# A change to a kernel

A Trainium2 kernel in raw Bass. Each change is traced through the code before it is run; then its result is given, and at the end why.

## The inputs

The reference program's inputs, by name, type and shape:

~~~text
x: float32 [16, 128, 256]
ctx_2048: float32 [16, 128, 256]
g_xattn: float32 [2]
g_ffn: float32 [2]
L0_xattn_Wq: float32 [256, 256]
L0_xattn_bq: float32 [256]
L0_xattn_Wkv: float32 [256, 512]
L0_xattn_bkv: float32 [512]
L0_xattn_Wp: float32 [256, 256]
L0_xattn_bp: float32 [256]
L0_ffn_w_norm: float32 [256]
L0_ffn_w_router: float32 [256, 32]
L0_ffn_w_gate: float32 [32, 256, 176]
L0_ffn_w_up: float32 [32, 256, 176]
L0_ffn_w_down: float32 [32, 176, 256]
L0_ffn_sw_gate: float32 [256, 704]
L0_ffn_sw_up: float32 [256, 704]
L0_ffn_sw_down: float32 [704, 256]
L0_ffn_w_shared_gate: float32 [256, 1]
L1_xattn_time_decay: float32 [256]
L1_xattn_time_first: float32 [256]
L1_ffn_gate_w: float32 [256, 8]
L1_ffn_w_gate: float32 [8, 256, 176]
L1_ffn_w_up: float32 [8, 256, 176]
L1_ffn_w_down: float32 [8, 176, 256]
L1_ffn_sw_gate: float32 [256, 352]
L1_ffn_sw_up: float32 [256, 352]
L1_ffn_sw_down: float32 [352, 256]
~~~

## The kernel

This version passes the check below. Parts that the changes do not touch are left out, as marked.

~~~python
from contextlib import ExitStack, contextmanager
import numpy as np
import concourse.bass as bass
from concourse import mybir
ALU = mybir.AluOpType
ACT = mybir.ActivationFunctionType
AX = mybir.AxisListType
F32 = mybir.dt.float32
BF16 = mybir.dt.bfloat16
F16 = mybir.dt.float16
U8 = mybir.dt.uint8
U16 = mybir.dt.uint16
U32 = mybir.dt.uint32
ds = bass.ds
P = 128
# ... lines 16 to 41 left out
    def wait(self, waiter, marks, back=0):
# ... lines 43 to 88 left out
def program(nc, a, out, stop=None):
    x, ctx_in = a["x"], a["ctx_2048"]
    B, T, C = x.shape
# ... lines 92 to 116 left out
    with ExitStack() as whole:
# ... lines 118 to 129 left out
        bank = whole.enter_context(nc.psum_tensor("bank", [P, 8, 512], F32))
# ... lines 131 to 149 left out
        ident_b = sb("ident_b", [P, P], BF16)
# ... lines 151 to 175 left out
        NW0 = len(WID0)
        SLOTS, RING, YRING = 10, 6, 4
        EPAY = [C + i * K0 for i in range(4)]
        late_sems = ("turned_outputs", "outputs_copied", "projections", "projections_added", "group_statistics", "deviations",
                     "rows_normalised", "turned_rows", "rows_copied", "router_products", "logits_copied", "exponents_ready",
                     "router_exponentials", "choices_marked", "places_counted", "places_taken", "destinations_ready", "residuals_ready",
                     "gate_products", "gates_passed", "up_products", "hidden_ready", "shared_answers", "shared_answers_added",
                     "constants_ready", "vector_steps", "scale_logs", "groups_combined")
        sm_ = {n: sem("f0_" + n) for n in late_sems}
        mix_sems = ("pool_steps", "fades_spread", "starts_ready", "numbers_ready", "destinations_ready", "rows_copied", "keys_normalised",
                    "keys_turned", "mixed_ready", "mixed_turned", "rows_normalised", "rows_turned", "exponentials", "mixed_added",
                    "logits_copied", "router_products", "choices_marked", "places_taken", "places_counted", "places_copied", "counts_ready",
# ... lines 188 to 203 left out
        before, every = sb("before", [P, P], BF16), sb("every", [P, P], BF16)
# ... lines 205 to 212 left out
        with ExitStack() as attention:
# ... lines 214 to 225 left out
            with ExitStack() as prepare:
# ... lines 227 to 260 left out
                m_idb = pool([m_id], lambda e: e.tensor_copy(ident_b[:], ident[:]))
# ... lines 262 to 306 left out
                def keep_running(n, b):
                    for i in range(n):
                        mm = nc.tensor.matmul(bank[:, b, :], ident_b[:], ident_b[:].unsqueeze(1).broadcast_to([P, 4, P]), start=True, stop=True)
# ... lines 310 to 350 left out
                def quantise(m_in, banks, premult, sc, rc, y):
# ... lines 352 to 357 left out
                    m_y = dve([m], lambda e: e.tensor_tensor(y, src, rc.unsqueeze(2).broadcast_to([P, G * H, HD]), ALU.mult))
# ... lines 359 to 374 left out
                def quantise_k(g):
# ... lines 376 to 378 left out
                    m = dve([m], lambda e: e.tensor_tensor(heads(y2), heads(y2), sc.unsqueeze(2).broadcast_to([P, G * H, HD]), ALU.mult))
# ... lines 380 to 383 left out
                def turn_back(what, g, m_in, src, put):
                    for k in range(G):
                        view = bank[:, 6 + k % 2, :].bitcast(BF16)
                        m = transposes(m_in + [M.get("bank free %d" % (k % 2))],
                                       [(view[:, p * P:(p + 1) * P], src[:, k, 2 * p:2 * p + 2, :].rearrange("p h d -> p (h d)"))
                                        for p in range(NPAIR)], ident_b[:])
# ... lines 390 to 412 left out
                def turn_values():
                    for c in range(CK):
                        for b in range(2):
                            view = bank[:, 2 * c + b, :].bitcast(BF16)
                            mt = transposes([M["v whole", c], M["v out", NG - 1], M["q read", NG - 1]],
                                            [(view[:, k * P:(k + 1) * P], vint[:, c, (8 * b + k) * P:(8 * b + k + 1) * P]) for k in range(8)], ident_b[:])
# ... lines 419 to 463 left out
            rnorm = sa("rnorm", [P, 2, H])
            LN255 = float(np.log(255.0))
            LEAD, BEHIND, BYTES = 6 * NBLOCK, 4, 4
            unit = [flat(3, 5), flat(5, 7)]
            s_blk, s_max = sem("score_blocks_for_maximum"), sem("maxima_taken")
            s_shift, s_scaled, s_bias = sem("group_maxima_joined"), sem("shifts_scaled"), sem("biases_ready")
            s_unit, s_exp = sem("score_units_ready"), sem("exponentials_finished")
            s_turn = [sem(f"weights_turned_{k}") for k in range(3)]
            s_wide, s_val = sem("weights_widened"), sem("head_values_summed")
            s_ofree, s_rn, s_rnv = sem("tile_outputs_taken"), sem("normalisers_added"), sem("normalisers_inverted")
            def half(n):
                return slice(KB * (n % 2), KB * (n % 2) + KB)
            def last_reduction(block):
                return 2 * (block // 3) + (1 if block % 3 == 2 else 0)
            NRED = last_reduction(NBLK - 1) + 1
            group_of = [(0, 2), (2, 2)] + [(n, 4) for n in range(4, NHEAD, 4)]
            group_end = {last_reduction(NBLOCK * (n0 + k) - 1): (n0, k) for n0, k in group_of}
            group_index = {n: i for i, (n0, k) in enumerate(group_of) for n in range(n0, n0 + k)}
            tile_end = {last_reduction(NBLOCK * (H * (t + 1) + BEHIND + 1) + LEAD): t for t in range(NT)}
            def fill_maxima(pe, block, count):
                for b in range(block, min(block + count, NBLK)):
                    j, k = divmod(b, 3)
                    if j > 0:
                        pe.wait_ge(s_max, 2 * j - 1 if k < 2 else 2 * j)
                    pair, kb, parity = b // (2 * NBLOCK), b % (2 * NBLOCK) // 2, b % 2
                    n = 2 * pair + parity
                    t, h = divmod(n, H)
                    if k == 2:
                        pe.wait_ge(s_q2[t % 2], 32 * (t // 2 + 1))
                        q, rows = query2[:, t % 2, h, :], slice(0, P)
                    else:
                        q, rows = qT_all[half(h), h // 2, t * P:(t + 1) * P], half(h)
                    pe.matmul(bank[:, k, :], q, kT[rows, h // 2, kb * 512:(kb + 1) * 512], start=True, stop=True).then_inc(s_blk, 1)
                return min(block + count, NBLK)
            def fill_unit(pe, u):
                if u >= NUNIT:
                    return u
                n, first = u // 2, u % 2 * 1024
                t, h = divmod(n, H)
                if u % (2 * H) == 0:
                    pe.wait_ge(s_q2[t % 2], 32 * (t // 2 + 1))
                if u >= 2:
                    pe.wait_ge(s_exp, u - 1)
                for v in range(2):
                    mm = pe.matmul(unit[u % 2][:, v * 512:(v + 1) * 512], query2[:, t % 2, h, :],
                                   kT[:, h // 2, first + v * 512:first + (v + 1) * 512], start=True, stop=True)
                mm.then_inc(s_unit, 1)
                return u + 1
            def sum_values(pe, step, count, u):
                for step in range(step, step + count):
                    m, r = divmod(step, NT)
                    t, h = divmod(m, H)
                    if m >= NHEAD or u < NUNIT and m + BEHIND + (2 if h == 0 else 1) > u // 2:
                        return step
                    if r == 0:
                        pe.wait_ge(s_wide, m + 1)
                        if h == 0 and t > 0:
                            pe.wait_ge(s_ofree, t)
                    mm = pe.matmul(bank[:, 7, h * HD:(h + 1) * HD], weight[:, m % 3, r // 2, :, r % 2], v_sb[:, r, h * HD:(h + 1) * HD],
                                   start=(r == 0), stop=(r == NT - 1))
                    if r == NT - 1:
                        mm.then_inc(s_val, 1)
                return step + 1
            def turn_outputs(pe, g, b):
                for c in range(CK):
                    for k in range(G):
                        mm = pe.transpose(bank[:, b + c, k * P:(k + 1) * P], attn[:, g * G + k, c * P:(c + 1) * P], ident[:])
                mm.then_inc(sm_["turned_outputs"], 1)
            def project_half(pe, g, half, b):
                pe.wait_ge(sm_["outputs_copied"], g + 1)
                for k in (2 * half, 2 * half + 1):
                    pe.matmul(bank[:, b, (k % 2) * C:(k % 2 + 1) * C], ones_row[:], bp_row[:], start=True, stop=False)
                    for c in range(CK):
# ... lines 537 to 542 stand in the diff
                    block = fill_maxima(pe, block, 2)
                    u = fill_unit(pe, u)
                    block = fill_maxima(pe, block, 1)
                    step = sum_values(pe, step, 9, u)
                    block = fill_maxima(pe, block, 2)
                    u = fill_unit(pe, u)
                    block = fill_maxima(pe, block, 1)
                    step = sum_values(pe, step, 9, u)
                    u = fill_unit(pe, u)
                    step = sum_values(pe, step, 9, u)
                def unit_and_values():
                    nonlocal u, step
                    u = fill_unit(pe, u)
                    step = sum_values(pe, step, 9, u)
                unit_and_values()
                unit_and_values()
                pe.wait_ge(s_max, NRED)
                turn_outputs(pe, 0, 0)
                unit_and_values()
                project_half(pe, 0, 0, 2)
                unit_and_values()
                project_half(pe, 0, 1, 0)
                unit_and_values()
                pe.wait_ge(sm_["projections_added"], 2)
                turn_outputs(pe, 1, 0)
                unit_and_values()
                project_half(pe, 1, 0, 2)
                unit_and_values()
                project_half(pe, 1, 1, 0)
                unit_and_values()
                pe.wait_ge(sm_["projections_added"], 4)
                turn_outputs(pe, 2, 0)
                unit_and_values()
                project_half(pe, 2, 0, 2)
                unit_and_values()
                project_half(pe, 2, 1, 0)
                while u < NUNIT or step < NT * NHEAD:
                    unit_and_values()
            vector_steps = {"n": 0}
            def step_of(ve, instruction):
                vector_steps["n"] += 1
                return instruction.then_inc(sm_["vector_steps"], 1)
            def settled(ve):
                ve.wait_ge(sm_["vector_steps"], vector_steps["n"])
            def add_projection(ve, g, banks):
                for k in range(G):
                    t = g * G + k
                    if k % 2 == 0:
                        ve.wait_ge(sm_["projections"], 2 * g + k // 2 + 1)
                    m = ve.scalar_tensor_tensor(x_sb[:, t, :], bank[:, banks[k // 2], (k % 2) * C:(k % 2 + 1) * C], tgates[:, 0:1], x_sb[:, t, :],
                                                ALU.mult, ALU.add)
                    if k % 2:
                        m.then_inc(sm_["projections_added"], 1)
                ve.wait_ge(sm_["projections_added"], 2 * (g + 1))
                for t in tiles(g):
                    m = ve.bn_stats(stats[:, t, :], x_sb[:, t, :])
                step_of(ve, m)
                settled(ve)
                for t in tiles(g):
                    m = ve.bn_aggr(mv[:, t, :], stats[:, t, :])
                m.then_inc(sm_["group_statistics"], 1)
            def finish_tile(ve, t):
                ve.wait_ge(s_rn, t + 1)
                ve.reciprocal(rnorm[:, t % 2, :], rnorm[:, t % 2, :]).then_inc(s_rnv, 1)
                ve.wait_ge(s_rnv, t + 1)
                ve.wait_ge(s_val, H * (t + 1))
                ve.tensor_tensor(attn[:, t, :].rearrange("p (h d) -> p h d", h=H),
                                 bank[:, 7, 0:C].rearrange("p (h d) -> p h d", h=H),
                                 rnorm[:, t % 2, :].unsqueeze(2).broadcast_to([P, H, HD]), ALU.mult).then_inc(s_ofree, 1)
            def attention_vector(ve):
                def copy_outputs(g):
                    ve.wait_ge(sm_["turned_outputs"], g + 1)
                    if g >= 2:
# ... lines 616 to 689 left out
        with ExitStack() as ffn:
            sf = buffers(ffn)
            sw = sf("sw", [P, 2 * CK * FS0 + NW0 * C])
            swg = sw[:, 0:CK * FS0].rearrange("p (c n) -> p c n", c=CK)
            swu = sw[:, CK * FS0:2 * CK * FS0].rearrange("p (c n) -> p c n", c=CK)
            swd = sw[:, 2 * CK * FS0:].rearrange("p (c n) -> p c n", c=NW0)
            hT, sil = sf("hT", [P, NW0, 512]), sf("sil", [P, 2, 512])
# ... lines 697 to 710 left out
            def shared_hidden_tensor(pe, i, g, c0, c1):
                for c in range(c0, c1):
                    n, w = i * NW0 + c, WID0[c]
# ... lines 714 to 721 left out
            def shared_answers_tensor(pe, i, g, k0=0, k1=G):
                pe.wait_ge(sm_["hidden_ready"], NW0 * (i + 1))
                if i == 0:
                    pe.wait_ge(sm_["projections_added"], 2 * NG)
                for k in range(k0, k1):
# ... lines 727 to 729 left out
                    for c, w in enumerate(WID0):
                        mm = pe.matmul(bank[:, 6 + k % 2, 0:C], hT[0:w, c, k * P:(k + 1) * P], swd[0:w, c, :], start=c == 0, stop=c == NW0 - 1)
                    mm.then_inc(sm_["shared_answers"], 1)
            def shared_scalar(ac, i, c0, c1):
                for c in range(c0, c1):
                    n, w = i * NW0 + c, WID0[c]
# ... lines 736 to 739 left out
            def shared_hidden_vector(ve, i, c0, c1):
                for c in range(c0, c1):
                    n, w = i * NW0 + c, WID0[c]
                    ve.wait_ge(sm_["gates_passed"], n + 1)
                    ve.wait_ge(sm_["up_products"], n + 1)
                    if i > 0 and c == 0:
                        ve.wait_ge(sm_["shared_answers"], G * i)
                    ve.tensor_tensor(hT[0:w, c, :], sil[0:w, n % 2, :], bank[0:w, 1, :], ALU.mult).then_inc(sm_["hidden_ready"], 1)
            def shared_answers_vector(ve, i, g, k0=0, k1=G):
                for k in range(k0, k1):
                    t = g * G + k
                    ve.wait_ge(sm_["shared_answers"], i * G + k + 1)
                    ve.wait_ge(sm_["residuals_ready"], g + 1)
                    ve.scalar_tensor_tensor(x_sb[:, t, :], bank[:, 6 + k % 2, 0:C], sgate[:, t:t + 1], x_sb[:, t, :],
                                            ALU.mult, ALU.add).then_inc(sm_["shared_answers_added"], 1)
            taken = {"n": 0}
            def carve(n):
                taken["n"] += n
                return spare[:, taken["n"] - n:taken["n"]]
            lg = carve(NT * (E0 + 1)).rearrange("p (g k e) -> p g k e", g=NG, k=G)
            ex = carve(NT * (E0 + K0 + 1)).rearrange("p (g k e) -> p g k e", g=NG, k=G)
            top8 = carve(NT * 8).rearrange("p (t k) -> p t k", k=8)
            idx8 = carve(NT * 8).bitcast(U32).rearrange("p (t k) -> p t k", k=8)
            hot = carve(2 * G * K0 * E0).rearrange("p (b t e) -> p b t e", b=2, e=E0)
            picked = carve(G * K0 * E0).rearrange("p (t e) -> p t e", e=E0)
            mask = carve(NT * E0 // 2).bitcast(BF16).rearrange("p (t e) -> p t e", e=E0)
            ge, slot = carve(G * E0).rearrange("p (t e) -> p t e", e=E0), carve(2 * G * E0).rearrange("p (b t e) -> p b t e", b=2, e=E0)
            destf, put = carve(NT * K0), carve(NT * K0).bitcast(U32).rearrange("p (t k) -> p t k", k=K0)
            total, share = carve(NT), carve(NT)
            def front_sync(sp):
                full = FS0 // P * P
                sp.wait_ge(s_ofree, NT)
                sp.dma_start(swg, a["L0_ffn_sw_gate"].rearrange("(c p) n -> p c n", p=P)).then_inc(s_wf, 16)
                sp.dma_start(swu, a["L0_ffn_sw_up"].rearrange("(c p) n -> p c n", p=P)).then_inc(s_wf, 16)
                sp.dma_start(swd[:, 0:FS0 // P, :], a["L0_ffn_sw_down"][0:full, :].rearrange("(c p) n -> p c n", p=P)).then_inc(s_wf, 16)
                sp.dma_start(swd[0:FS0 - full, FS0 // P, :], a["L0_ffn_sw_down"][full:, :]).then_inc(s_wf, 16)
                for e in range(SLOTS):
                    load_expert(sp, e)
            def front_pool(po):
                for g in range(NG):
                    po.wait_ge(sm_["destinations_ready"], g + 1)
                    for t in tiles(g):
                        for k in range(K0):
                            po.indirect_dma_start(out=dispatched, out_offset=bass.IndirectOffsetOnAxis(ap=put[:, t, k:k + 1], axis=0),
                                                  in_=rows0[:, t, :], in_offset=None, bounds_check=E0 * CAP - 1,
                                                  oob_is_err=False).then_inc(s_scatter, 16)
            def front_tensor(pe):
                def turn_rows(g):
                    if g > 0:
                        pe.wait_ge(sm_["rows_copied"], g)
                    pe.wait_ge(sm_["rows_normalised"], g + 1)
                    for c in range(CK):
                        for k in range(G):
                            mm = pe.transpose(bank[:, 4 + c, k * P:(k + 1) * P], rows0[:, g * G + k, c * P:(c + 1) * P], ident[:])
                    mm.then_inc(sm_["turned_rows"], 1)
                def router(g):
                    pe.wait_ge(sm_["rows_copied"], g + 1)
                    if g > 0:
                        pe.wait_ge(sm_["logits_copied"], g)
                    for k in range(G):
                        t = g * G + k
                        for c in range(CK):
                            mm = pe.matmul(bank[:, 2, k * (E0 + 1):(k + 1) * (E0 + 1)], xT[:, c, t * P:(t + 1) * P], wrt[:, c, :],
                                           start=c == 0, stop=c == CK - 1)
                    mm.then_inc(sm_["router_products"], 1)
                def places(g):
                    pe.wait_ge(sm_["choices_marked"], g + 1)
                    if g > 0:
                        pe.wait_ge(sm_["places_taken"], g)
                    at = bank[:, 3, 0:G * E0]
                    pe.matmul(at, every[:], number[:].unsqueeze(1).broadcast_to([P, G, E0]), start=True, stop=False)
                    for t in range(g * G + G - 1):
                        first = max(t + 1 - g * G, 0)
                        pe.matmul(at[:, first * E0:], every[:], mask[:, t:t + 1, :].broadcast_to([P, G - first, E0]), start=False, stop=False)
                    pe.matmul(at, before[:], mask[:, g * G:(g + 1) * G, :], start=False, stop=True).then_inc(sm_["places_counted"], 1)
                def hidden0(i, c0, c1):
                    shared_hidden_tensor(pe, i, i, c0, c1)
                def answers0(i):
# ... lines 818 to 823 stand in the diff
                pe.wait_ge(s_wr, 32)
                router(0)
                turn_rows(1)
                project_half(pe, 3, 0, 6)
                project_half(pe, 3, 1, 7)
                places(0)
                router(1)
# ... lines 831 to 836 stand in the diff
                hidden0(0, 2, 3)
                turn_rows(3)
                places(2)
                hidden0(0, 3, 4)
                router(3)
                hidden0(0, 4, 6)
                answers0(0)
                hidden0(1, 0, 1)
                places(3)
                hidden0(1, 1, 6)
                answers0(1)
            def front_scalar(ac):
                def copy_outputs(g):
                    ac.wait_ge(sm_["turned_outputs"], g + 1)
                    ac.copy(aT[:, g % 2, :, :].rearrange("p c n -> p (c n)"), flat(0, 2)).then_inc(sm_["outputs_copied"], 1)
                def deviations(g0, g1, logs):
                    s = slice(g0 * G, g1 * G)
                    ac.wait_ge(sm_["group_statistics"], g1)
                    ac.activation(dev[:, 0, s], mv[:, s, 1], ACT.Ln, bias=eps_ln[:], scale=1.0).then_inc(sm_["scale_logs"], 1)
                    ac.activation(dev[:, 1, s], mv[:, s, 1], ACT.Ln, bias=eps_both[:], scale=1.0 + RMS_EPS).then_inc(sm_["scale_logs"], 1)
                    ac.wait_ge(sm_["scale_logs"], logs)
                    ac.activation(rec[:, :, s], dev[:, :, s], ACT.Exp, scale=-0.5).then_inc(sm_["deviations"], g1 - g0)
                def copy_rows(g):
                    ac.wait_ge(sm_["turned_rows"], g + 1)
                    for c in range(CK):
                        m = ac.activation(xT[:, c, g * 512:(g + 1) * 512], bank[:, 4 + c, :], ACT.Copy, scale=wnp[:, c:c + 1])
                    m.then_inc(sm_["rows_copied"], 1)
                def copy_logits(g):
                    ac.wait_ge(sm_["router_products"], g + 1)
                    ac.copy(lg[:, g, :, :].rearrange("p k e -> p (k e)"), bank[:, 2, 0:G * (E0 + 1)]).then_inc(sm_["logits_copied"], 1)
                def exponentials(g):
                    ac.wait_ge(sm_["exponents_ready"], g + 1)
                    ac.activation(ex[:, g, :, :], ex[:, g, :, :], ACT.Exp).then_inc(sm_["router_exponentials"], 1)
                def residuals(g):
                    ac.wait_ge(sm_["rows_normalised"], g + 1)
                    for t in tiles(g):
                        m = ac.activation(x_sb[:, t, :], x_sb[:, t, :], ACT.Identity, bias=xb[:, t:t + 1], scale=xa[:, t:t + 1])
                    m.then_inc(sm_["residuals_ready"], 1)
                ac.wait_ge(s_wn, 16)
                deviations(0, 3, 2)
                residuals(0)
                copy_rows(0)
                copy_outputs(3)
                copy_logits(0)
                exponentials(0)
                copy_rows(1)
                residuals(1)
                deviations(3, 4, 4)
                copy_logits(1)
                residuals(2)
                exponentials(1)
                shared_scalar(ac, 0, 0, 1)
                copy_rows(2)
                shared_scalar(ac, 0, 1, 2)
                copy_logits(2)
                exponentials(2)
                shared_scalar(ac, 0, 2, 3)
                residuals(3)
                copy_rows(3)
                shared_scalar(ac, 0, 3, 4)
                copy_logits(3)
                exponentials(3)
                shared_scalar(ac, 0, 4, 6)
                shared_scalar(ac, 1, 0, 6)
            def front_vector(ve):
                def step(instruction):
                    return step_of(ve, instruction)
                def settle():
                    settled(ve)
                def normalise(g):
                    s = slice(g * G, (g + 1) * G)
                    ve.wait_ge(sm_["deviations"], g + 1)
                    ve.wait_ge(sm_["group_statistics"], g + 1)
                    settle()
                    step(ve.scalar_tensor_tensor(nm[:, :, s], mv[:, s, 0].unsqueeze(1).broadcast_to([P, 2, G]), -1.0, rec[:, :, s], ALU.mult, ALU.mult))
# ... lines 912 to 918 left out
                def choose(g):
# ... lines 920 to 929 left out
                    ve.tensor_tensor(ex[:, g, :, 0:E0], lg[:, g, :, 0:E0], top8[:, s, 0:1].broadcast_to([P, G, E0]), ALU.subtract)
                    ve.tensor_tensor(ex[:, g, :, E0:E0 + K0], top8[:, s, 0:K0], top8[:, s, 0:1].broadcast_to([P, G, K0]),
# ... lines 932 to 935 left out
                    step(ve.tensor_tensor(hot[:, g % 2, :, :].rearrange("p (t k) e -> p t k e", k=K0),
                                          number1[:].unsqueeze(1).unsqueeze(1).broadcast_to([P, G, K0, E0]),
                                          rows0[:, s, EPAY[0]:EPAY[1]].unsqueeze(3).broadcast_to([P, G, K0, E0]), ALU.is_equal))
# ... lines 939 to 942 left out
                def place(g):
# ... lines 944 to 946 left out
                    step(ve.tensor_tensor(ge[:], at, limit[:].unsqueeze(1).broadcast_to([P, G, E0]), ALU.is_ge))
                    settle()
                    ve.scalar_tensor_tensor(slot[:, g % 2, :, :].rearrange("p t e -> p (t e)"), ge[:].rearrange("p t e -> p (t e)"), FAR,
                                            bank[:, 3, 0:G * E0], ALU.mult, ALU.add).then_inc(sm_["places_taken"], 1)
# ... lines 951 to 953 left out
                    ve.wait_ge(sm_["places_taken"], g + 1)
                    step(ve.tensor_tensor(picked[:].rearrange("p (t k) e -> p t k e", k=K0), hot[:, g % 2, :, :].rearrange("p (t k) e -> p t k e", k=K0),
                                          slot[:, g % 2, :, :].unsqueeze(2).broadcast_to([P, G, K0, E0]), ALU.mult))
# ... lines 957 to 965 left out
                    ve.tensor_tensor(rows0[:, s, EPAY[2]:EPAY[3]], ex[:, g, :, E0:E0 + K0], share[:, s].unsqueeze(2).broadcast_to([P, G, K0]),
                                     ALU.mult).then_inc(sm_["destinations_ready"], 1)
                def hidden0(i, c0, c1):
                    shared_hidden_vector(ve, i, c0, c1)
# ... lines 970 to 981 left out
                hidden0(0, 0, 1)
                place(1)
                hidden0(0, 1, 2)
                choose(2)
                hidden0(0, 2, 3)
                place(2)
                hidden0(0, 3, 4)
                choose(3)
                hidden0(0, 4, 6)
                answers0(0)
                hidden0(1, 0, 1)
                place(3)
                hidden0(1, 1, 6)
# ... lines 995 to 1000 left out
            with ExitStack() as experts:
# ... lines 1002 to 1095 left out
                def experts_vector(ve):
                    def read_payload(e):
                        ve.wait_ge(s_er[e % RING], 16 * (e // RING + 1))
                        pay = erow[:, e % RING, EPAY[0]:EPAY[1]].unsqueeze(1).broadcast_to([P, 2, K0])
# ... lines 1100 to 1143 left out
            with ExitStack() as mixing:
# ... lines 1145 to 1165 left out
                with ExitStack() as keys:
# ... lines 1167 to 1227 left out
                    def second_hidden_tensor(pe, g, c):
                        n, w = NG * NW0 + NW1 * g + c, WID1[c]
# ... lines 1230 to 1238 left out
                    def second_answers_tensor(pe, g, k0, k1):
                        pe.wait_ge(sm_["hidden_ready"], NG * NW0 + NW1 * (g + 1))
                        for k in range(k0, k1):
                            n = (NG + g) * G + k
                            pe.wait_ge(sm_["shared_answers_added"], n - 1)
                            for c, w in enumerate(WID1):
                                mm = pe.matmul(bank[:, 6 + k % 2, 0:C], hT[0:w, c, k * P:(k + 1) * P], v1d[0:w, c, :], start=c == 0, stop=c == NW1 - 1)
                            mm.then_inc(sm_["shared_answers"], 1)
                    def mixing_tensor(pe):
                        def turn_keys(g):
                            pe.wait_ge(mx_["keys_normalised"], g + 1)
                            for c in range(CK):
                                for k in range(G):
                                    mm = pe.transpose(bank[:, 4 + c, k * P:(k + 1) * P], rows0[:, g * G + k, c * P:(c + 1) * P], ident[:])
                            mm.then_inc(mx_["keys_turned"], 1)
                        def turn_mixed(g):
                            pe.wait_ge(mx_["mixed_ready"], g + 1)
                            for k in range(G):
                                for c in range(CK):
                                    mm = pe.transpose(bank[:, 2 + k // 2, (k % 2) * C + c * P:(k % 2) * C + (c + 1) * P], y[:, g % 2, c, k * P:(k + 1) * P], ident[:])
                            mm.then_inc(mx_["mixed_turned"], 1)
                        def turn_rows(g):
                            pe.wait_ge(mx_["rows_normalised"], g + 1)
                            for c in range(CK):
                                for k in range(G):
                                    mm = pe.transpose(bank[:, 4 + c, k * P:(k + 1) * P], rows0[:, g * G + k, c * P:(c + 1) * P], ident[:])
                            mm.then_inc(mx_["rows_turned"], 1)
                        def keys_taken(g):
                            pe.wait_ge(mx_["exponentials"], g + 1)
                        def mixed_taken(g):
                            pe.wait_ge(mx_["mixed_added"], g + 1)
                        def small_copied(logits, counted):
                            pe.wait_ge(mx_["logits_copied"], logits)
                            pe.wait_ge(mx_["places_copied"], counted)
                        def router(g, answers_taken):
                            pe.wait_ge(mx_["rows_copied"], g + 1)
                            pe.wait_ge(sm_["shared_answers_added"], answers_taken)
                            if g > 0:
                                pe.wait_ge(mx_["places_copied"], 1 if g < 3 else 2)
                            else:
                                pe.wait_ge(s_v1, 16 * (3 + NW1))
                            for k in range(G):
                                t = g * G + k
                                for c in range(CK):
                                    mm = pe.matmul(bank[:, 6, k * E1:(k + 1) * E1], xT[:, c, t * P:(t + 1) * P], w1r[:, c, :], start=c == 0, stop=c == CK - 1)
                            mm.then_inc(mx_["router_products"], 1)
                        def places(g, answers_taken):
                            pe.wait_ge(mx_["choices_marked"], g + 1)
                            pe.wait_ge(sm_["shared_answers_added"], answers_taken)
                            pe.wait_ge(mx_["logits_copied"], (1, 3, 4, 4)[g])
                            if g > 0:
                                pe.wait_ge(mx_["places_copied"], g)
                            else:
                                pe.wait_ge(mx_["numbers_ready"], 1)
                            at = bank[:, 6, 0:G * E1]
                            pe.matmul(at, every[:], region[:].unsqueeze(1).broadcast_to([P, G, E1]), start=True, stop=False)
                            for t in range(g * G + G - 1):
                                first = max(t + 1 - g * G, 0)
                                pe.matmul(at[:, first * E1:], every[:], mask1[:, t:t + 1, :].broadcast_to([P, G - first, E1]), start=False, stop=False)
                            pe.matmul(at, before[:], mask1[:, g * G:(g + 1) * G, :], start=False, stop=True).then_inc(mx_["places_counted"], 1)
                        def counts():
                            for t in range(NT):
                                mm = pe.matmul(bank[:, 2, 0:E1], every[:], mask1[:, t, :], start=t == 0, stop=t == NT - 1)
                            mm.then_inc(mx_["counts_ready"], 1)
                        def hidden0(i, c):
                            shared_hidden_tensor(pe, i, i, c, c + 1)
                        def answers0(i, k):
                            shared_answers_tensor(pe, i, i, k, k + 1)
                        pe.wait_ge(sx_["answers_weighted"], E0)
                        for c in range(NW0):
                            hidden0(2, c)
                        answers0(2, 0)
                        answers0(2, 1)
                        turn_keys(0)
                        answers0(2, 2)
# ... lines 1314 to 1320 stand in the diff
                        answers0(3, 0)
                        answers0(3, 1)
                        mixed_taken(0)
                        turn_mixed(1)
                        answers0(3, 2)
                        keys_taken(1)
                        turn_rows(0)
                        answers0(3, 3)
                        router(0, 15)
                        second_hidden_tensor(pe, 0, 0)
                        second_hidden_tensor(pe, 0, 1)
                        places(0, 15)
                        turn_keys(2)
                        second_hidden_tensor(pe, 0, 2)
                        small_copied(1, 1)
# ... lines 1336 to 1352 stand in the diff
                        mixed_taken(2)
                        turn_mixed(3)
                        second_answers_tensor(pe, 1, 2, 4)
                        places(1, 23)
                        second_hidden_tensor(pe, 2, 0)
                        second_hidden_tensor(pe, 2, 1)
# ... lines 1359 to 1364 stand in the diff
                        places(3, 25)
                        mixed_taken(3)
                        counts()
                        small_copied(4, 4)
                        second_answers_tensor(pe, 2, 2, 4)
                        for c in range(NW1):
                            second_hidden_tensor(pe, 3, c)
                        second_answers_tensor(pe, 3, 0, 4)
                    def mixing_scalar(ac):
                        def count(name):
                            done[name] = done.get(name, 0) + 1
                            return done[name]
                        done = {}
                        def scales(g, name):
                            s = slice(g * G, (g + 1) * G)
                            ac.wait_ge(mx_[name + "_statistics"], g + 1)
                            ac.activation(std[:, s], mv[:, s, 1], ACT.Ln, bias=eps_ln[:], scale=1.0).then_inc(mx_["logs"], 1)
                            ac.wait_ge(mx_["logs"], count("logs"))
                            ac.activation(rstd[:, s], std[:, s], ACT.Exp, scale=-0.5).then_inc(mx_[name + "_scales"], 1)
                        def normalise(g, name, signal):
                            ac.wait_ge(mx_[name + "_offsets"], g + 1)
                            for t in tiles(g):
                                m = ac.activation(rows0[:, t, 0:C], x_sb[:, t, :], ACT.Identity, bias=nmr[:, t:t + 1], scale=rstd[:, t:t + 1])
                            m.then_inc(mx_[signal], 1)
                        def exponentials(g):
                            ac.wait_ge(mx_["keys_turned"], g + 1)
                            if g > 0:
                                ac.wait_ge(mx_["keys_summed"], g)
                            else:
                                ac.wait_ge(mx_["starts_ready"], 1)
                            if g >= 2:
                                ac.wait_ge(mx_["mixed_ready"], g - 1)
                            ac.activation(turns(ek[:])[:, :, 1:T], flat(4, 6).rearrange("p (s n) -> p s n", n=T)[:, :, 0:T - 1], ACT.Exp).then_inc(mx_["keys_raised"], 1)
                            for c in range(CK):
                                m = ac.activation(eu[:, g % 2, c, :], bank[:, 4 + c, :], ACT.Exp, bias=u_first[:, c:c + 1])
                            m.then_inc(mx_["exponentials"], 1)
                        def inverse(g):
                            ac.wait_ge(mx_["denominators"], g + 1)
                            if g >= 2:
                                ac.wait_ge(mx_["mixed_ready"], g - 1)
                            ac.activation(wide(inv[g % 2]), wide(eu[:, g % 2, :, :]), ACT.Ln).then_inc(mx_["denominator_logs"], 1)
                            ac.wait_ge(mx_["denominator_logs"], g + 1)
                            ac.activation(wide(inv[g % 2]), wide(inv[g % 2]), ACT.Exp, scale=-1.0).then_inc(mx_["inverses"], 1)
                        def copy_rows(g):
                            ac.wait_ge(mx_["rows_turned"], g + 1)
                            ac.copy(xT[:, :, g * 512:(g + 1) * 512], flat(4, 6).rearrange("p (c n) -> p c n", c=CK)).then_inc(mx_["rows_copied"], 1)
                        def copy_logits(g):
                            ac.wait_ge(mx_["router_products"], g + 1)
                            ac.copy(lg1[:, g * G:(g + 1) * G, :].rearrange("p k e -> p (k e)"), bank[:, 6, 0:G * E1]).then_inc(mx_["logits_copied"], 1)
                        def copy_places(g):
                            ac.wait_ge(mx_["places_counted"], g + 1)
                            if g >= 2:
                                ac.wait_ge(mx_["places_taken"], g - 1)
                            ac.copy(at1[:, g % 2, :], bank[:, 6, 0:G * E1]).then_inc(mx_["places_copied"], 1)
                        def router_exponentials(g):
                            s = slice(g * G, (g + 1) * G)
                            ac.wait_ge(mx_["exponents_ready"], g + 1)
                            ac.activation(ex1[:, s, :], ex1[:, s, :], ACT.Exp).then_inc(mx_["router_exponentials"], 1)
                        def silu1(g, c):
                            n, w = NG * NW0 + NW1 * g + c, WID1[c]
                            ac.wait_ge(sm_["gate_products"], n + 1)
                            ac.wait_ge(sm_["hidden_ready"], n - 1)
                            ac.activation(sil[0:w, n % 2, :], bank[0:w, 0, :], ACT.Silu).then_inc(sm_["gates_passed"], 1)
                        ac.wait_ge(mx_["decays_bounded"], 1)
                        ac.activation(decay[:], decay[:], ACT.Exp).then_inc(mx_["decay_steps"], 1)
                        ac.wait_ge(mx_["decay_steps"], 1)
                        ac.activation(decay[:], decay[:], ACT.Exp, scale=-1.0).then_inc(mx_["decay_steps"], 1)
                        ac.wait_ge(mx_["decay_steps"], 2)
                        for c in range(4):
                            shared_scalar(ac, 2, c, c + 1)
                        ac.wait_ge(s_got[0], 16 * G)
                        for c in range(CK):
                            m = ac.activation(fade[:, c, :], ctxT[:, c, 0:512], ACT.Identity, bias=decay[:, c:c + 1], scale=0.0)
                        m.then_inc(mx_["fades_spread"], 1)
                        scales(0, "first")
                        shared_scalar(ac, 2, 4, NW0)
# ... lines 1441 to 1449 left out
                        shared_scalar(ac, 3, 3, NW0)
# ... lines 1451 to 1493 left out
                    def mixing_vector(ve):
# ... lines 1495 to 1569 left out
                        def choose(g):
# ... lines 1571 to 1579 left out
                            ve.tensor_tensor(ex1[:, s, :], best[:, s, :], best[:, s, 0:1].broadcast_to([P, G, E1]), ALU.subtract).then_inc(mx_["exponents_ready"], 1)
# ... lines 1581 to 1585 left out
                            step(ve.tensor_tensor(hot1[:, g % 2, :, :].rearrange("p (t k) e -> p t k e", k=K1),
                                                  kind1[:].unsqueeze(1).unsqueeze(1).broadcast_to([P, G, K1, E1]),
                                                  rows0[:, s, C:C + K1].unsqueeze(3).broadcast_to([P, G, K1, E1]), ALU.is_equal))
# ... lines 1589 to 1592 left out
                        def place(g):
                            s, sk_ = slice(g * G, (g + 1) * G), slice(g * G * K1, (g + 1) * G * K1)
                            ve.wait_ge(mx_["places_copied"], g + 1)
                            ve.tensor_tensor(picked1[:].rearrange("p (t k) e -> p t k e", k=K1), hot1[:, g % 2, :, :].rearrange("p (t k) e -> p t k e", k=K1),
                                             at1[:, g % 2, :].rearrange("p (t e) -> p t e", e=E1).unsqueeze(2).broadcast_to([P, G, K1, E1]),
                                             ALU.mult).then_inc(mx_["places_taken"], 1)
                            ve.wait_ge(mx_["router_exponentials"], g + 1)
                            step(ve.tensor_reduce(total1[:, s], ex1[:, s, :], AX.X, ALU.add))
                            ve.wait_ge(mx_["places_taken"], g + 1)
# ... lines 1602 to 1608 left out
                            ve.tensor_tensor(rows0[:, s, C + 2 * K1:C + 3 * K1], ex1[:, s, 0:K1], share1[:, s].unsqueeze(2).broadcast_to([P, G, K1]),
                                             ALU.mult).then_inc(mx_["destinations_ready"], 1)
                        def tables():
                            def over(v):
                                return v.unsqueeze(1).broadcast_to([P, NB1, E1])
                            def along(v):
                                return v.unsqueeze(2).broadcast_to([P, NB1, E1])
# ... lines 1616 to 1640 left out
                        def second_hidden(g, c):
                            n, w = NG * NW0 + NW1 * g + c, WID1[c]
# ... lines 1643 to 1654 left out
                        def hidden0(i, c):
                            shared_hidden_vector(ve, i, c, c + 1)
# ... lines 1657 to 1662 left out
                        hidden0(2, 0)
                        hidden0(2, 1)
                        combine(0)
                        hidden0(2, 2)
                        hidden0(2, 3)
                        combine(1)
                        hidden0(2, 4)
                        hidden0(2, 5)
# ... lines 1671 to 1679 left out
                        hidden0(3, 0)
                        sum_keys(1)
                        hidden0(3, 1)
                        hidden0(3, 2)
# ... lines 1684 to 1686 left out
                        hidden0(3, 3)
                        hidden0(3, 4)
                        add_mixed(0)
                        hidden0(3, 5)
# ... lines 1691 to 1746 left out
                with ExitStack() as experts1:
# ... lines 1748 to 1780 left out
                    def experts1_tensor(pe):
# ... lines 1782 to 1816 left out
                        pe.wait_ge(sm_["hidden_ready"], NG * (NW0 + NW1))
# ... lines 1818 to 1855 left out
                    def experts1_vector(ve):
                        def read_payload(b):
                            ve.wait_ge(s_er[(E0 + b) % RING], 16 * ((E0 + b) // RING + 1))
                            pay = erow1[:, (E0 + b) % RING, C:C + K1].unsqueeze(1).broadcast_to([P, 2, K1])
# ... lines 1860 to 1924 left out
~~~

## The check

Each version is built for the chip and then run in the instruction-level simulator with its race detector on. The run must end, and the outputs must be finite and agree with the reference within bounds. A version can fail by a data race, a semaphore race, a deadlock, NaN or inf, wrong values, a read of memory that it has not written, or a refusal by the build. The simulator fills memory that was never written with NaN and refuses most reads of bytes that still belong to an earlier tile.

## Change 1, to the kernel above

~~~diff
--- before.py
+++ after.py
@@ -537,6 +537,9 @@
                         mm = pe.matmul(bank[:, b, (k % 2) * C:(k % 2 + 1) * C], aT[:, g % 2, c, k * P:(k + 1) * P], wp[:, c, :],
                                        start=False, stop=c == CK - 1)
                 mm.then_inc(sm_["projections"], 1)
+            def keep_running_tensor(pe, n, b):
+                for i in range(n):
+                    pe.matmul(bank[:, b, C:2 * C], ident_b[:], ident_b[:].unsqueeze(1).broadcast_to([P, 2, P]), start=True, stop=True)
             def attention_tensor(pe):
                 block, u, step = fill_maxima(pe, 0, LEAD), 0, 0
                 while block < NBLK:
@@ -818,6 +821,7 @@
                     shared_answers_tensor(pe, i, i)
                 pe.wait_ge(s_exp, NUNIT)
                 turn_rows(0)
+                keep_running_tensor(pe, 14, 3)
                 pe.wait_ge(s_ofree, NT)
                 pe.wait_ge(sm_["projections_added"], 6)
                 turn_outputs(pe, 3, 0)
@@ -831,6 +835,7 @@
                 pe.wait_ge(s_wf, 64)
                 hidden0(0, 0, 1)
                 turn_rows(2)
+                keep_running_tensor(pe, 24, 3)
                 places(1)
                 hidden0(0, 1, 2)
                 router(2)
@@ -1314,7 +1319,9 @@
                         keys_taken(0)
                         turn_keys(1)
                         answers0(2, 3)
-                        for c in range(NW0 - 1):
+                        hidden0(3, 0)
+                        keep_running_tensor(pe, 14, 7)
+                        for c in range(1, NW0 - 1):
                             hidden0(3, c)
                         turn_mixed(0)
                         hidden0(3, NW0 - 1)
@@ -1336,17 +1343,20 @@
                         second_answers_tensor(pe, 0, 0, 2)
                         keys_taken(2)
                         turn_rows(1)
+                        keep_running_tensor(pe, 8, 7)
                         router(1, 17)
                         small_copied(2, 1)
                         second_answers_tensor(pe, 0, 2, 4)
                         turn_keys(3)
                         second_hidden_tensor(pe, 1, 0)
+                        keep_running_tensor(pe, 20, 7)
                         second_hidden_tensor(pe, 1, 1)
                         mixed_taken(1)
                         turn_mixed(2)
                         second_hidden_tensor(pe, 1, 2)
                         keys_taken(3)
                         turn_rows(2)
+                        keep_running_tensor(pe, 20, 7)
                         router(2, 19)
                         small_copied(3, 1)
                         second_answers_tensor(pe, 1, 0, 2)
@@ -1359,6 +1369,7 @@
                         turn_rows(3)
                         second_hidden_tensor(pe, 2, 2)
                         router(3, 23)
+                        keep_running_tensor(pe, 10, 7)
                         places(2, 23)
                         small_copied(4, 3)
                         second_answers_tensor(pe, 2, 0, 2)
~~~

### Trace

1. The diff, hunk by hunk.
- Hunk 1 defines `keep_running_tensor(pe, n, b)`: n matmuls into `bank[:, b, C:2 * C]` from `ident_b`, each `start=True, stop=True`, with no wait and no increment.
- Hunk 2 adds 14 of them on bank 3 in `front_tensor`, after `turn_rows(0)`.
- Hunk 3 adds 24 on bank 3, between `turn_rows(2)` and `places(1)`.
- Hunk 4 peels `hidden0(3, 0)` off the loop in `mixing_tensor` and adds 14 on bank 7 behind it.
- Hunk 5 adds 8, 20 and 20 on bank 7: after `turn_rows(1)`, after `second_hidden_tensor(pe, 1, 0)`, after `turn_rows(2)`.
- Hunk 6 adds 10 on bank 7 after `router(3, 23)`.

2. Are the operands legal? `project_half` packs `(k % 2) * C:(k % 2 + 1) * C` into one 512-column bank, so C is at most 256; the moving operand `broadcast_to([P, 2, P])` carries 256 columns, which fits C = 256. The output is then columns 256..511 of one bank, fp32, in PSUM. Both inputs are bf16 in SBUF. `ident_b` is written by `e.tensor_copy(ident_b[:], ident[:])` in the prepare phase, and the tensor engine reads it there in `turn_back`, long before these hunks. The name is defined in the attention block of `program`; a `with` block opens no Python scope, so `front_tensor` and `mixing_tensor` see it. No semaphore count changes.

3. What matters for the added writes? The Trainium skill, page "PSUM — Partial Sum Buffer", states that two engines on the same bank and quadrant at once collide even at disjoint columns, and that a `start=True` matmul clears the written-bits of the whole bank. All 128 partitions are written here, so every other engine's access to bank 3 or 7 has to be ordered against each burst.

4. Hunk 2, bank 3. In attention `unit = [flat(3, 5), flat(5, 7)]`, so bank 3 is read by the exponentials. The burst stands behind `pe.wait_ge(s_exp, NUNIT)`, which covers the last of them. The next access is `places(0)`, a later matmul on the same engine, opening with `start=True`. That page gives matmuls start and completion in program order, so the vector read behind `places_counted` follows the burst. Closed.

5. Hunk 3, bank 3 again. The tensor order is `places(0)`, `router(1)`, `s_wf`, `hidden0(0, 0, 1)`, `turn_rows(2)`, the burst, `places(1)`. `places(0)` fills `bank[:, 3, 0:G * E0]`, and the vector engine reads it in `place(0)`: the `is_ge` on `at`, then the `scalar_tensor_tensor` on `bank[:, 3, 0:G * E0]` that increments `places_taken` to 1. The tensor engine waits for it with `pe.wait_ge(sm_["places_taken"], g)` inside `places(1)`, which comes after the burst. Does an earlier wait imply it? `turn_rows(2)` waits on `rows_copied` ≥ 2 and `rows_normalised` ≥ 3.
- `rows_copied` ≥ 2 comes from scalar `copy_rows(1)`, which precedes `deviations(3, 4, 4)` and depends on no `place`.
- `rows_normalised` ≥ 3 comes from vector `normalise(2)`. If `place(0)` is before it on the vector queue, the chain may hold; otherwise the burst runs beside the read.
The vector order in lines 970 to 981 is left out, as are the waits of `shared_hidden_tensor`. This access stays open on the printed lines.

6. Does hunk 3 spoil the data of `places(0)`? Its group is closed with `stop=True`; the burst clears bits, not data. The columns overlap only if G·E0 exceeds 256. G·P = 512 gives G = 4, and `router` puts G·(E0 + 1) columns in one bank, so E0 ≤ 127; its value is left out. `places(1)` reopens with `start=True`, so its sums are sound.

7. Hunk 4, bank 7. `shared_answers_tensor` writes `bank[:, 6 + k % 2, 0:C]`: `answers0(2, 3)` has k = 3, bank 7, and raises `shared_answers` to 2·4 + 3 + 1 = 12. The vector engine waits `shared_answers` ≥ 12 and reads `bank[:, 7, 0:C]` in `shared_answers_vector`, raising `shared_answers_added` to 12. On the tensor queue the next lines are `hidden0(3, 0)` and then the burst of 14 into `bank[:, 7, 256:512]`. The burst has no wait of its own. Could `hidden0(3, 0)` hold it back? It has n = 3·6 + 0 = 18, and it writes banks 0 and 1, whose readers are the silu (`gates_passed`) and `shared_hidden_vector` (`hidden_ready`). Its waits are left out. A wait on `hidden_ready` ≥ 18 would be met by vector `hidden0(2, 5)`, which `shared_answers_tensor` already required (`NW0 * (i + 1)` = 18) before `answers0(2, 0)`; it cannot cover a read that follows `answers0(2, 3)`. On the printed lines nothing orders the vector read of bank 7 against the burst, and both become ready right after the same increment to 12. The bytes differ (0..255 against 256..511), the bank is the same.

8. Hunk 5, first burst. `second_answers_tensor(pe, 0, 0, 2)` runs k = 0 (n = 16, bank 6) and k = 1 (n = 17, bank 7), bringing `shared_answers` to 18. The vector add that frees bank 7 is the one that brings `shared_answers_added` to 18; the existing reuse confirms it, since k = 3 has n = 19 and waits for `n - 1` = 18. Between them stand `keys_taken(2)` (`exponentials` ≥ 3), `turn_rows(1)` (`rows_normalised` ≥ 2, from the scalar engine) and the burst. Neither is that count, and `router(1, 17)` after the burst asks only for 17, the bank 6 read. A second unordered pair on bank 7, unless left-out scalar and vector orders chain it.

9. Hunk 5, second and third bursts. `second_answers_tensor(pe, 0, 2, 4)` ends with n = 19 on bank 7, freed at count 20. The highest count waited before the second burst is 18. Before the third, `mixed_taken(1)` and `keys_taken(3)` intervene, and `router(2, 19)` again names only bank 6; the wait for 20 arrives with n = 21. Both bursts lack a printed order against the read.

10. Hunk 6. n = 23 (k = 3 of group 1) writes bank 7, freed at count 24. `router(3, 23)` waits for 23 only, so on the printed lines the burst of 10 has the same gap.

11. Can a burst break an accumulation or hang? Each answer group runs `start=c == 0` to `stop` inside one call, and no burst falls inside one, so no partial sum is overwritten. Readers of bank 7 take `0:C` only. The bursts add no waits, and the peeled loop keeps c = 0, 1, ..., NW0 − 2 in order, so no cycle appears.

12. Weighing. Values, shapes and counts stay right, and the bursts are clock-warming filler rather than a stub. The fault is a missing order on PSUM: tensor writes into a bank that the vector engine reads, with no semaphore between. Hunk 3 is met first in time but rests on left-out lines; hunk 4 is the firmest, with the write and the read released by the same increment, and on the printed lines hunks 5 and 6 repeat it. The accesses touch disjoint columns, so a check by byte address alone would let them through; by the bank rule they conflict. The forecast is a data race in the form of a PSUM bank conflict, on bank 3 at hunk 3 or on bank 7 at hunk 4.

Verdict before the run: it fails with a data race (chance of passing: 17 in 100).

### Result

The version failed with a data race.

~~~text
PsumBankConflict: PSUM bank conflict (core 0): PE WRITE(bank) and the earlier DVE READ(bank) both use PSUM bank 3, partitions 0-31, and nothing orders them: the earlier instruction is DVE instruction #990 and engine PE is only synchronized with DVE instructions through #988.
Prior Instruction I-15299 : DVE TensorScalarPtr wait:S[f0_vector_steps]>=19 out=[dt.float32@qspace_set+7584:[[8192, 128], [1, 128]]] in=[dt.float32@qspace_set+7456:[[8192, 128], [1, 128]], 1048576, dt.float32@bank_set+1536:[[4096, 128], [1, 128]]] op0=AluOpType.mult reverse0=False op1=AluOpType.add reverse1=False apply_transpose=False is_tensor_scalar_addr=False is_scalar_tensor_tensor=True is_tensor_tensor_scan=False negate_second_output=False  update:S[f0_places_taken]++1
Current Instruction I-14918 :  PE Matmult out=[dt.float32@bank_set+1792:[[4096, 128], [1, 256]]] in=[dt.bfloat16@ident_b_set:[[128, 128], [0, 2], [1, 128]], dt.bfloat16@ident_b_set:[[128, 128], [1, 128]]] start_tensor_calc=True stop_tensor_calc=True tile_size=(128, 128) tile_position=(0, 0) 
~~~

## Trying a fix

Step 5's open access: DVE #990 is `place(0)`'s bank 3 read raising `f0_places_taken`; PE is synchronized through #988. Hunk 3 needs that count. Steps 7 to 10 name bank 7's slips; those bursts belong in banks the next transposes or products reuse, behind those calls' own waits.

~~~diff
--- before.py
+++ after.py
@@ -836,4 +836,5 @@
                 hidden0(0, 0, 1)
                 turn_rows(2)
+                pe.wait_ge(sm_["places_taken"], 1)
                 keep_running_tensor(pe, 24, 3)
                 places(1)
@@ -1318,8 +1319,8 @@
                         answers0(2, 2)
                         keys_taken(0)
+                        keep_running_tensor(pe, 14, 5)
                         turn_keys(1)
                         answers0(2, 3)
                         hidden0(3, 0)
-                        keep_running_tensor(pe, 14, 7)
                         for c in range(1, NW0 - 1):
                             hidden0(3, c)
@@ -1344,5 +1345,6 @@
                         keys_taken(2)
                         turn_rows(1)
-                        keep_running_tensor(pe, 8, 7)
+                        pe.wait_ge(sm_["shared_answers_added"], 17)
+                        keep_running_tensor(pe, 8, 6)
                         router(1, 17)
                         small_copied(2, 1)
@@ -1350,12 +1352,13 @@
                         turn_keys(3)
                         second_hidden_tensor(pe, 1, 0)
-                        keep_running_tensor(pe, 20, 7)
                         second_hidden_tensor(pe, 1, 1)
                         mixed_taken(1)
+                        keep_running_tensor(pe, 20, 3)
                         turn_mixed(2)
                         second_hidden_tensor(pe, 1, 2)
                         keys_taken(3)
                         turn_rows(2)
-                        keep_running_tensor(pe, 20, 7)
+                        pe.wait_ge(sm_["shared_answers_added"], 19)
+                        keep_running_tensor(pe, 20, 6)
                         router(2, 19)
                         small_copied(3, 1)
@@ -1370,5 +1373,6 @@
                         second_hidden_tensor(pe, 2, 2)
                         router(3, 23)
-                        keep_running_tensor(pe, 10, 7)
+                        pe.wait_ge(mx_["logits_copied"], 4)
+                        keep_running_tensor(pe, 10, 6)
                         places(2, 23)
                         small_copied(4, 3)
~~~

Each burst now follows the count that frees its bank. Every added wait repeats one in the call directly after its burst, so no new cycle appears; the moved bursts use `keys_taken(0)` and `mixed_taken(1)`. No increments change, and the columns overwritten were already read. The remaining risk is a reader or a reuse of `ident_b`'s space in left-out lines, which seems small. Chance of passing: 92 in 100.

The patched version passed the check.

The pass confirms the bank 3 wait and the patch as a whole, though not on a chip. It is a cure: the same number of matmuls runs, each burst behind a count that frees its bank. The vector read that `mixed_added` counts stands in left-out lines, so that order rests on the run. The text before the patch puts the moved bursts "behind those calls' own waits"; two rely on the separate `keys_taken(0)` and `mixed_taken(1)` calls. Those two leave their original gaps, and the 10 now follow the logits copy. No run tested the bank 7 bursts alone, so their race is unproven, and the word "slips" for them went beyond the runs.

## Why change 1 failed

The deciding rule comes from the Trainium skill, page "PSUM — Partial Sum Buffer": two engines on one bank and quadrant must be ordered even at disjoint columns. Before the change, the wait inside `places(1)` stood between the vector read and the next tensor write to that bank. Hunk 3 puts 24 matmuls into bank 3 ahead of that wait, and no earlier wait of the tensor engine covers the read. On a chip an overlap in time raises `PSUM_COLLISION`, and the reader mostly gets wrong data, here the values for `slot`.

The trace in hindsight. Step 5 named the pair and left it open because the vector order is left out; the message closes it. Step 12 ranked it first in time but leaned on hunk 4. The message also settles step 2's C = 256 and step 6's doubt: G·E0 = 128, so the columns are disjoint. Step 11's "Readers of bank 7 take `0:C` only" is too wide: `project_half(pe, 3, 1, 7)` fills both halves of bank 7 for `add_projection`, though well before the bursts on that bank. Steps 7 to 10 rested on left-out waits and queue orders; their bank 7 conflicts are neither shown nor ruled out, since the first run stopped at bank 3 and the patched version keeps no burst on bank 7.

To carry over. When filler matmuls are added into unused columns of a PSUM bank, find the last access to that bank by another engine and check that a wait on its increment, or an earlier wait that implies it, stands before the filler, not only inside the real matmul group that follows it. Disjoint columns do not separate two engines on one bank and quadrant.
